# A change to a kernel

A Trainium2 kernel in raw Bass. Each change is traced through the code before it is run; then its result is given, and at the end why.

## The inputs

From the reference program:

~~~python
kernel_name = 'mk_gps_d2_gnn_r8_ede1a0'
~~~

The reference program's inputs, by name, type and shape:

~~~text
x: float32 [384, 1024]
src: int32 [12288]
dst: int32 [12288]
edge_type_5: int32 [12288]
L0_gnn_edge_type_weights: float32 [4]
L0_gnn_wq: float32 [1024, 1024]
L0_gnn_bq: float32 [1024]
L0_gnn_wk: float32 [1024, 1024]
L0_gnn_bk: float32 [1024]
L0_gnn_wv: float32 [1024, 1024]
L0_gnn_bv: float32 [1024]
L0_gnn_wiq: float32 [1024, 1024]
L0_gnn_biq: float32 [1024]
L0_gnn_wik: float32 [1024, 1024]
L0_gnn_bik: float32 [1024]
L0_gnn_wiv: float32 [1024, 1024]
L0_gnn_biv: float32 [1024]
L0_gnn_wo: float32 [1024, 1024]
L0_gnn_bo: float32 [1024]
L0_mix_beta: float32 [16]
L0_mix_Wq: float32 [1024, 1024]
L0_mix_bq: float32 [1024]
L0_mix_Wk: float32 [1024, 1024]
L0_mix_bk: float32 [1024]
L0_mix_Wv: float32 [1024, 1024]
L0_mix_bv: float32 [1024]
L0_mix_Wo: float32 [1024, 1024]
L0_mix_bo: float32 [1024]
L0_ffn_wqkv: float32 [24, 1024]
L0_ffn_w1: float32 [8, 704, 1024]
L0_ffn_w2: float32 [8, 1024, 352]
L1_gnn_W: float32 [1024, 1024]
L1_gnn_a: float32 [1, 2048]
L1_mix_W_Q: float32 [1024, 1024]
L1_mix_W_K: float32 [1024, 1024]
L1_mix_W_V: float32 [1024, 1024]
L1_mix_W_fc: float32 [1024, 1024]
L1_mix_gamma: float32 [1024]
L1_mix_beta: float32 [1024]
L1_ffn_centroids: float32 [8, 1024]
L1_ffn_w1: float32 [8, 1024, 512]
L1_ffn_b1: float32 [8, 512]
L1_ffn_w2: float32 [8, 512, 1024]
L1_ffn_b2: float32 [8, 1024]
L1_ffn_gamma: float32 [8, 1024]
L1_ffn_beta: float32 [8, 1024]
~~~

## The kernel

This version passes the check below. Parts that the changes do not touch are left out, as marked.

~~~python
from contextlib import ExitStack
import numpy as np
import concourse.bass as bass
from concourse import mybir
F32 = mybir.dt.float32
F16 = mybir.dt.float16
BF16 = mybir.dt.bfloat16
I32 = mybir.dt.int32
U32 = mybir.dt.uint32
ALU = mybir.AluOpType
ACT = mybir.ActivationFunctionType
AX = mybir.AxisListType
P = 128
N = 384
NB = N // P
D = 1024
KB = D // P
# ... lines 18 to 26 left out
NE = 8
# ... lines 28 to 39 left out
CAP = 128
LAST = F0 - 2 * P
ROUNDS = NB - 1
HC = CAP // 2
# ... lines 44 to 46 left out
PAIRS = NE // 2
DIRECT = 2
# ... lines 49 to 62 left out
T_Q = T_LN3 + 2 * NB
T_FE = T_Q + 8
D_W = NB - 1
D_FC = D_W + 2 * (NB - 1)
N_K = 2 * NB
N_V = N_K + 2 * NB
# ... lines 69 to 75 stand in the diff
        self.assigned = sem(tag + "assigned")
        self.ranked = sem(tag + "ranked")
        self.flagged = sem(tag + "flagged")
        self.slots = sem(tag + "slots")
        self.listed = sem(tag + "listed")
        self.rows_known = sem(tag + "rows_known")
# ... lines 82 to 85 left out
class PassSems:
    def __init__(self, sem, tag, kind, over):
        self.gathered = sem(tag + "gathered")
        self.weights = over and sem(tag + "weights")
        self.xt_ready = sem(tag + "xt_ready")
        self.xt_done = sem(tag + "xt_done")
# ... lines 92 to 113 left out
def program(nc, x, stream, c32, c16, cols_d, edges_d, erows_d, up0_d, dn0_d, wqkv_d, cent_d,
            bo_g, bo_m, a_lr, gam_d, bet_d, b2_d,
            xs, ys, yo, keys_d, w_lo, w_hi, n_lo, n_hi, out):
    with ExitStack() as ctx:
# ... lines 118 to 122 left out
        xr = sb("xr", [P, NB, D])
        xn = sb("xn", [P, NB, D])
        xnT = sb("xnT", [P, KB, N])
        Y = sb("Y", [P, 6, KB * N])
# ... lines 127 to 151 left out
        cent = sb("cent", [P, KB, NE])
        idx = sb("idx", [P, 48], U32)
        flag = sb("flag", [P, 2], I32)
        st = sb("st", [P, NB, 12])
        mv = sb("mv", [P, NB, 2])
# ... lines 157 to 160 left out
        rstd = sb("rstd", [P, NB])
# ... lines 162 to 164 left out
        tick = sb("tick", [P, 4 * NB])
        spw = sb("spw", [P, 4, 4])
        al = sb("al", [P, NB])
        ar = sb("ar", [P, NB])
        bank = [ctx.enter_context(nc.psum_tensor(f"bank{i}", [P, 512], F32)) for i in range(8)]
        ident = k32[:, 0:128]
# ... lines 171 to 173 left out
        ones = k32[:, 386:514]
# ... lines 175 to 179 left out
        iota = k16[:, 0:384]
        id16 = k16[:, 384:512]
        id384 = k16[:, 512:640]
        token = k16[:, 640:643]
# ... lines 184 to 187 left out
        def pair_banks(i):
            return ((0, 1), (3, 7))[i % 2]
        def YT(s):
            return Y[:, s, :].rearrange("p (k n) -> p k n", k=KB)
        def YN(s):
            return Y[:, s, :].rearrange("p (b d) -> p b d", b=NB)
        landed = [sem(f"landed{r}") for r in range(SLOTS)]
        chunk_used = sem("chunk_used")
# ... lines 196 to 202 left out
        xs_stored = sem("xs_stored")
        back_in = [sem(f"back_in{b}") for b in range(NB)]
        R0, R1 = RouteSems(sem, "r0_"), RouteSems(sem, "r1_")
        M0, M1s = PassSems(sem, "m0_", 0, False), PassSems(sem, "m1_", 1, False)
        O0, O1 = PassSems(sem, "o0_", 0, True), PassSems(sem, "o1_", 1, True)
        odd_gathered = sem("odd_gathered")
        upper_done = sem("upper_done")
# ... lines 210 to 212 left out
        dstep = sem("dstep")
# ... lines 214 to 217 left out
        act_input = sem("act_input")
        act_output = sem("act_output")
        pe_output = sem("pe_output")
        pe_input = sem("pe_input")
        xn_ready = sem("xn_ready")
        tp_ready = sem("tp_ready")
        t_evicted = sem("t_evicted")
# ... lines 225 to 255 left out
        x2_done = sem("x2_done")
# ... lines 257 to 259 left out
        zf_done = sem("zf_done")
        xh_ready = sem("xh_ready")
        feats_added = sem("feats_added")
        gates_ready = sem("gates_ready")
        turned_ready = sem("turned_ready")
# ... lines 265 to 275 left out
        S = G[:, 0:4 * NB * N].rearrange("p (u b n) -> p u b n", u=4, b=NB)
        PT = G[:, 4608:4608 + 4 * NB * N].rearrange("p (u b n) -> p u b n", u=4, b=NB)
        XgT = [Y[:, a, o:o + 1024].rearrange("p (k n) -> p k n", k=KB) for a, o in ((0, 0), (2, 1024))]
        Xg = Y[:, 0, 1024:2048]
# ... lines 280 to 286 left out
        kept_sums = [xnT[:].rearrange("p k n -> p (k n)").rearrange("p (a n) -> p a n", a=6),
                     Y[:, 3, :].rearrange("p (a n) -> p a n", a=6)]
        spread_T = [Y[:, 1, 1024:1024 + N], Y[:, 1, 2432:2432 + N]]
        back1 = Y[:, 4, :].rearrange("p (b d) -> p b d", b=NB)
        dnb = Y[0:LAST, 2, 0:1024]
        dnb_over = G[0:LAST, 8192:9216]
        slot = Y[:, 5, 0:1536].bitcast(F16).rearrange("p (b e n) -> p b e n", b=NB, e=NE)
        hslot = Y[:, 5, 0:768].bitcast(F16).rearrange("p (b e n) -> p b e n", b=NB, e=NE)
# ... lines 295 to 300 stand in the diff
        V1 = G[:, 4608:4608 + NB * 1040].rearrange("p (b a c) -> p b a c", b=NB, a=8)
        CET = G[:, 1040:1040 + NB * N].rearrange("p (b n) -> p b n", b=NB)
        eT = G[:, 2304:2304 + NB * N].rearrange("p (b n) -> p b n", b=NB)
        dg = G[:, 3456:3456 + NB * P].rearrange("p (b n) -> p b n", b=NB)
        rden = Y[:, 3, 0:2 * N].rearrange("p (q n) -> p q n", q=2)
        rsm = G[:, 3860:3860 + NB]
        rsi = G[:, 3864:3864 + NB]
        a_l = Y[:, 5, 0:1024]
# ... lines 309 to 319 left out
        Xgs = [Xg, g8[8]]
# ... lines 321 to 323 left out
        def _(sp):
            for b in range(NB):
                sp.dma_start(xr[:, b, :], x[b * P:(b + 1) * P, :]).then_inc(x_in[b], 16)
# ... lines 327 to 335 left out
            def load_keys(layer):
                for q in range(2):
                    sp.dma_start(rows[:, q, :].rearrange("p (t n) -> p t n", t=GT_),
                                 keys_d[bass.ds((layer + HG * q) * GT_, GT_), :].unsqueeze(0)
                                 .to_broadcast([P, GT_, P])).then_inc(key_rows_in, 16)
# ... lines 341 to 371 left out
            def next_up(e):
                for j in range(4):
                    sp.wait_ge(M0.up_used, 4 * e - 3 + j)
                    load_up(e, j)
            next_up(1)
            with sp.Fori(2, NE) as e:
                next_up(e)
                sp.wait_ge(M0.dn_used, e - 1)
                load_dn(e - 1)
            sp.wait_ge(M0.dn_used, NE - 1)
# ... lines 382 to 414 left out
            for r in range(5, 7):
                load_w2(0, r)
            load_b2(0)
            for r in range(SLOTS):
                sp.wait_ge(chunk_used, CH_F1 - 7 + r)
# ... lines 420 to 426 stand in the diff
            for i in range(2, PAIRS):
                for j in range(4):
                    sp.wait_ge(M1s.up_used, 4 * i - 7 + j)
                    for r in (j, 4 + j):
                        load_w1(i, r)
            for i in range(1, PAIRS):
                if i < PAIRS - 1:
                    for j in range(4):
                        sp.wait_ge(M1s.dn_used, 4 * i - 3 + j)
# ... lines 436 to 439 left out
            for half in range(2):
                for b in range(NB):
                    sp.wait_ge(y_ready, 3 * half + b + 1)
                    o = slice(half * 512, (half + 1) * 512)
                    sp.dma_start(out[b * P:(b + 1) * P, o], xr[:, b, o]).then_inc(stored, 16)
            sp.wait_ge(stored, 32 * NB)
        @block.gpsimd
        def _(pool):
# ... lines 448 to 492 left out
            pool.wait_ge(xn_ready, NB)
            for b in range(NB):
                pool.tensor_tensor(xr[:, b, :], xr[:, b, :], rows[:, 0, :], ALU.add).then_inc(bias_added, 1)
            pool.wait_ge(bias_added, NB)
            pool.dma_start(rows[:, 0, :], gam_d.to_broadcast([P, D])).then_inc(l1_rows_in, 16)
            pool.dma_start(rows[:, 1, :], bet_d.to_broadcast([P, D])).then_inc(l1_rows_in, 16)
            def gather(dst, src, col, done):
# ... lines 500 to 514 stand in the diff
                    pool.wait_ge(S.y_stored, 16 * turns - 16)
                for b in range(NB):
                    if b == (S is M0):
                        pool.wait_ge(S.y_stored, 16 * turns)
                    for c in range(choices):
                        gather(to[:, c * NB + b, :], ys[0:(turns - (S is M0 and b == 0)) * CAP, :], 8 + c * NB + b, back_in[b])
            def overflow(R, S, kind, choices, rounds, last):
                for v in range(rounds * NE):
# ... lines 523 to 532 left out
                    else:
# ... lines 534 to 536 left out
                        pool.dma_start(b2row, b2_d[e].to_broadcast([P, D])).then_inc(S.weights, 16)
                    gather(Xg, xs, 16 + v, S.gathered)
                pool.wait_ge(R.over_known, rounds + 1)
                for n in range(choices * NB):
                    pool.wait_ge(S.turn, rounds * NE + n + 1)
                    gather(Xg, yo[0:rounds * NE * CAP, :], last + n, S.back)
            def branch(R, layer):
                pool.wait_ge(R.flagged, 1)
                return pool.value_load(flag[0:1, layer:layer + 1])
            experts(R0, M0, NE)
            over0 = branch(R0, 0)
            give_back(R0, M0, 2, NE - 1, back)
            with pool.If(over0 > 0):
# ... lines 550 to 557 stand in the diff
            pool.wait_ge(M1s.up_used, 4 * (PAIRS - 1))
            give_back(R1, M1s, 1, PAIRS - DIRECT, back1)
            with pool.If(over1 > 0):
                overflow(R1, O1, 1, 1, ROUNDS1, 40)
        @block.scalar
        def _(act):
            step = Chain(act, astep)
            act.dma_start(ident, c32[:, 0:P]).then_inc(x_in[0], 16)
# ... lines 566 to 570 left out
            def store_block(src, b):
                act.dma_start(xs[b * P:(b + 1) * P, :], src[:, b, :]).then_inc(xs_stored, 16)
            def seed(n, b=0, z=NB):
                act.wait_ge(var_ready, n + 1)
                act.activation(lnv[:, b:z], ve[:, b:z], ACT.Sqrt).then_inc(rstd_seed, 1)
            def evict_half(first, b, i):
                act.wait_ge(tp_ready, first + 2 * b + i + 1)
                act.activation(xnT[:, 4 * i:4 * i + 4, b * P:(b + 1) * P],
                               bank[i][:].rearrange("p (k n) -> p k n", k=4), ACT.Copy).then_inc(t_evicted, 1)
# ... lines 580 to 583 left out
            for b in range(NB):
                for i in range(2):
                    n = 2 * b + i
                    act.wait_ge(tp_ready, n + 1)
                    act.activation(xnT[:, 4 * i:4 * i + 4, b * P:(b + 1) * P],
                                   bank[n % 4][:].rearrange("p (k n) -> p k n", k=4), ACT.Copy).then_inc(t_evicted, 1)
# ... lines 590 to 593 left out
            act.activation(spw[:, 2, :], spw[:, 1, :], ACT.Exp, scale=-1.0).then_inc(beta_exp, 1)
            act.wait_ge(act_input, EW)
            act.activation(spw[:, 1, :], spw[:, 3, :], ACT.Ln).then_inc(act_output, 1)
            act.dma_start(wqkv[:], wqkv_d).then_inc(biases_and_gates_in, 16)
            act.dma_start(cent[:], cent_d).then_inc(biases_and_gates_in, 16)
            def evict_T(layer, m):
# ... lines 600 to 607 left out
                act.wait_ge(chunk_used, layer * 8 + m + 1)
                act.activation(dst, bank[m % 2][:, 0:N], ACT.Identity, bias=bi, scale=sc).then_inc(t_evicted, 1)
# ... lines 610 to 627 left out
            act.dma_start(rows[:, 0, :], bo_g.to_broadcast([P, D])).then_inc(biases_and_gates_in, 16)
            act.dma_start(rows[:, 1, :], bo_m.to_broadcast([P, D])).then_inc(biases_and_gates_in, 16)
            act.wait_ge(mixs_ready, 8)
            with act.Fori(0, 2) as j:
                for m in range(KB):
                    act.wait_ge(chunk_used, CH_B + 8 * j + m + 1)
                    act.activation(Y[:, bass.ds(j, 1), m * N:(m + 1) * N].rearrange("p a n -> p (a n)"),
                                   bank[m % 2][:, 0:N], ACT.Identity,
                                   bias=sbias[:, bass.ds(j * 8 + 48 + m, 1)],
                                   scale=scale[:, bass.ds(j * 8 + 48 + m, 1)]).then_inc(t_evicted, 1)
# ... lines 638 to 672 left out
            def store_normed(b):
                act.wait_ge(xn_ready, NB + b + 1)
# ... lines 675 to 722 left out
            def act_experts(S):
# ... lines 724 to 740 left out
                for half in range(2):
                    act.activation(Xg[:, half * 512:(half + 1) * 512], bank[5 + half][:], ACT.Copy).then_inc(S.y_done, 1)
            def pair_rows_T(i):
                act.wait_ge(M1s.xt_ready, 2 * i + 1)
# ... lines 745 to 751 left out
                last.then_inc(M1s.xt_done, 1)
            def pair_hidden(i):
                act.wait_ge(M1s.ht_ready, i + 1)
# ... lines 755 to 760 left out
                last.then_inc(M1s.ht_done, 1)
            def next_b2(i):
                act.wait_ge(M1s.y_done, i)
# ... lines 764 to 777 left out
            def act_overflow(R, S, kind, layer, rounds):
                act.wait_ge(R.flagged, 1)
# ... lines 780 to 804 left out
            act.wait_ge(act_input, ZE)
            act.activation(eT[:], eT[:], ACT.Exp).then_inc(act_output, 1)
# ... lines 807 to 812 left out
            act.wait_ge(act_input, EL)
            act.activation(Y[:, 5, :], Y[:, 5, :], ACT.Exp).then_inc(act_output, 1)
            for m in range(KB):
                act.wait_ge(chunk_used, CH_L1 + 24 + m + 1)
                act.activation(YT(1)[:, m, :], bank[m % 2][:, 0:N], ACT.Sigmoid).then_inc(t_evicted, 1)
            def three_seeds(b):
                for n in range(7 + 3 * b, 10 + 3 * b):
                    seed(n, b, b + 1)
            def store_features(b):
                act.wait_ge(xh_ready, b + 1)
                store_block(YN(3), b)
            three_seeds(0)
            store_features(0)
            evict_block(TP0 + 4 * NB, 0)
# ... lines 827 to 837 stand in the diff
        def _(pe):
            def turn_block(base, normed_before, b):
                pe.wait_ge(xn_ready, normed_before + b + 1)
                for i in range(2):
                    pe.wait_ge(t_evicted, base + 2 * b + i - 1)
                    for k in range(4):
                        last = pe.transpose(bank[i][:, k * P:(k + 1) * P],
                                            xn[:, b, (4 * i + k) * P:(4 * i + k + 1) * P], ident)
                    last.then_inc(tp_ready, 1)
            def keep_busy(n, to):
                for _ in range(n):
                    pe.matmul(bank[to][:, 0:N], id16, iota, start=True, stop=True)
            def logits(base, W, n, b):
                pe.wait_ge(t_evicted, base + 2 * b + 2)
                for k in range(KB):
                    last = pe.matmul(bank[2][:, b * n:(b + 1) * n], xtok(k, b), W[:, k, :],
                                     start=(k == 0), stop=(k == KB - 1))
                if b == NB - 1:
                    last.then_inc(pe_output, 1)
# ... lines 857 to 868 left out
            def chunk_T(r, rhs, free, arrived, to):
                pe.wait_ge(landed[r], arrived)
                pe.wait_ge(t_evicted, free)
# ... lines 872 to 894 left out
            def xtok(k, b):
                return xnT[:, k, b * P:(b + 1) * P]
# ... lines 897 to 906 left out
            for b in range(NB):
                pe.wait_ge(xn_ready, b + 1)
                for i in range(2):
                    n = 2 * b + i
                    if n >= 4:
                        pe.wait_ge(t_evicted, n - 3)
# ... lines 913 to 915 left out
                    last.then_inc(tp_ready, 1)
            pe.wait_ge(t_evicted, T_A)
# ... lines 918 to 936 left out
            def scores(g):
# ... lines 938 to 940 left out
                for a in range(2):
                    o = slice(a * DH, (a + 1) * DH)
                    pe.matmul(bank[2 * (g % 2) + a][:, 0:N], Y[o, 0, p * N + b * P:p * N + (b + 1) * P],
                              Y[o, 1, p * N:(p + 1) * N], start=True, stop=True).then_inc(scores_ready, 1)
# ... lines 945 to 1005 left out
            def raw_logits(b, half):
                pe.wait_ge(t_evicted, T_LN2 + 2 * b + half + 1)
                to = bank[2][:, b * 24:(b + 1) * 24] if b < NB - 1 else bank[5][:, 0:24]
# ... lines 1009 to 1042 left out
            def list_rows(R, turns, of, spare):
                keep_busy(3, spare)
                for e in range(turns):
                    if e:
                        keep_busy(1, spare)
                    pe.wait_ge(R.slots, e + 1 if turns == NE else min(e, 1) + 1)
                    for b in range(NB):
                        last = pe.matmul(bank[3 if e == 0 else 4][:, e:e + 1], of(b, e), token[:, b:b + 1],
                                         start=(b == 0), stop=(b == NB - 1))
                    if e == 0 or e == turns - 1:
                        last.then_inc(R.listed, 1)
# ... lines 1054 to 1133 left out
            def down0(e):
                if isinstance(e, int) and e == NE - 1:
                    down(M0, e, 0, G, dnb_over, lambda j: pe.wait_ge(dn_last, 32), True)
# ... lines 1137 to 1139 left out
            def pe_overflow(R, S, kind, layer, rounds):
                pe.wait_ge(R.flagged, 1)
# ... lines 1142 to 1174 left out
            for b in range(NB):
                for half in range(2):
                    o = slice(half * 512, (half + 1) * 512)
                    if b == 0:
                        if half:
                            pe.wait_ge(M0.y_done, NE)
                        pe.matmul(last_sums[3 * half][:], late_T[:, 3 * P:4 * P], Yb[:, o], start=True, stop=False)
                        pe.wait_ge(M0.y_done, NE + half)
# ... lines 1183 to 1188 left out
            for b in range(NB):
                pe.wait_ge(t_evicted, T_LN3 + 2 * b + 2)
# ... lines 1191 to 1194 left out
            layer_N(0, xtok, arr(1), lambda half: pe.wait_ge(hkv_done, 2 * NB - 1 + half))
# ... lines 1196 to 1198 left out
            last.then_inc(pe_output, 1)
            layer_N(0, xtok, arr(2), lambda half: pe.wait_ge(hkv_done, N_K + 3 * half + 3))
# ... lines 1201 to 1223 left out
            def attend(a):
                pe.wait_ge(t_evicted, T_Q + a + 1)
# ... lines 1226 to 1247 left out
                        last = pe.matmul(bank[2 + 3 * half][:], attended(2 * (r % 4) + k), ring[:, r, k * 512:(k + 1) * 512],
                                         start=(r % 4 == 0 and k == 0), stop=(r % 4 == 3 and k == 1))
                last.then_inc(block_done, 1)
            def fc_block(b, half):
                block_rows(b, range(4 * half, 4 * half + 4), tok(2), 0, True, True, half)
            for half in range(2):
# ... lines 1254 to 1280 stand in the diff
                for h in range(2):
                    for k in range(4):
                        last = pe.transpose(bank[pair_banks(i)[h]][:, k * P:(k + 1) * P],
# ... lines 1284 to 1295 stand in the diff
                            pe.wait_ge(landed[r], 16 * (CH_F1 // 8 + i))
                    elif j == 0:
                        pe.wait_ge(dn_in, 32 * (NE - 1) + 16 * SLOTS)
                    for k in range(2):
                        for a in range(2):
                            last = pe.matmul(bank[2][a * HC:(a + 1) * HC, :],
                                             XgT[i % 2][:, 2 * j + k, a * HC:(a + 1) * HC], w1_of[i][4 * a + j][:, k * 512:(k + 1) * 512],
                                             start=(j == 0 and k == 0), stop=(j == 3 and k == 1),
                                             skip_group_check=True)
                    last.then_inc(M1s.up_used, 1)
            def down_pair(i):
# ... lines 1307 to 1312 stand in the diff
                        pe.wait_ge(quarter_in[j], 16 * NE + 32 * i + 32)
                        for k in range(2):
                            for a in range(2):
                                last = pe.matmul(bank[5 + half][a * HC:(a + 1) * HC, :],
                                                 hT[:, 2 * kk + k, a * HC:(a + 1) * HC],
                                                 w2_of[i][4 * a + j][:, k * 512:(k + 1) * 512],
# ... lines 1319 to 1331 stand in the diff
                last = pe.matmul(sums[3 * half + b][:], spread_T[n][:, b * P:(b + 1) * P], Yp[:, o:o + 512],
                                 start=(n == 0), stop=(n == DIRECT - 1), skip_group_check=True)
                if n == DIRECT - 1:
                    last.then_inc(spread_done, 1)
            pe.wait_ge(M1s.y_done, PAIRS - 1)
            for m in range(6):
                if m == 5:
                    pe.wait_ge(M1s.ht_done, PAIRS)
                spread(0, m // 3, m % 3, Yb)
            down_pair(PAIRS - 1)
            for half in range(2):
                pe.wait_ge(M1s.y_done, PAIRS + half)
# ... lines 1344 to 1347 left out
        def _(v):
            step = Chain(v, dstep)
            tt, ts, stt = v.tensor_tensor, v.tensor_scalar, v.scalar_tensor_tensor
            def half_stats(src, b, half):
                return v.bn_stats(st[:, b, 6 * half:6 * half + 6], src[:, b, half * 512:(half + 1) * 512])
            def aggregate(b):
                step(v.bn_aggr(mv[:, b, :], st[:, b, :]))
            def rstd_of(n, b=0, z=NB):
                ts(ve[:, b:z], mv[:, b:z, 1], EPS, None, ALU.add).then_inc(var_ready, 1)
# ... lines 1357 to 1376 left out
            def normalise_block(dst, src, b, done):
                ts(dst[:, b, :], src[:, b, :], mv[:, b, 0:1], rstd[:, b:b + 1],
                   ALU.subtract, ALU.mult).then_inc(done, 1)
# ... lines 1380 to 1382 left out
            rstds(0, xr, lambda b: v.wait_ge(x_in[b], 16 if b else 32))
            normalise(xn, xr, xn_ready)
            def dedup(layer, q):
# ... lines 1386 to 1388 left out
                elif q == 0:
                    v.wait_ge(key_rows_in, 32 * layer)
# ... lines 1391 to 1404 left out
                ts(ridx[:, g8], spot[:, 1, :], beyond, None, ALU.add).then_inc(spots_ready, 1)
# ... lines 1406 to 1413 left out
            ts(spw[:, 3, :], spw[:, 2, :], 1.0, None, ALU.add).then_inc(act_input, 1)
# ... lines 1415 to 1423 left out
            v.wait_ge(act_input, EW)
            v.wait_ge(act_output, EW)
# ... lines 1426 to 1437 left out
            with v.Fori(0, 2) as s:
                step.enter(s, 7)
                v.wait_ge(t_evicted, 8 * s + T_A + 8)
                z = Y[:, bass.ds(s, 1), :].rearrange("p a n -> p (a n)")
                stt(tmp[0], z, -1.0, z, ALU.mult, ALU.min).then_inc(sp_in, 1)
                dedups(s + 1)
                v.wait_ge(sp_out, 2 * s + 1)
                ts(tmp[0], tmp[1], 1.0, None, ALU.add).then_inc(sp_in, 1)
# ... lines 1446 to 1490 left out
            def weigh(g):
# ... lines 1492 to 1495 left out
                for u in (q, q + 1):
                    ts(S[:, u, b, :], S[:, u, b, :], rinv[:, u, b:b + 1], None, ALU.mult).then_inc(normed, 1)
# ... lines 1498 to 1516 left out
            def small(a, n):
                return w[:, a:a + n]
# ... lines 1519 to 1528 left out
            gat = small(72, 24)
            gat3 = gat.rearrange("p (b e) -> p b e", b=NB)
            m1, m2, i1, dlt = small(3, 3), small(6, 3), small(9, 3), small(0, 3)
            eq = small(96, 24)
            eq3 = eq.rearrange("p (b e) -> p b e", b=NB)
            oh1 = small(120, 24).rearrange("p (b e) -> p b e", b=NB)
# ... lines 1535 to 1539 left out
            def first_max(l3, mx, dst, i1=i1, a=0, z=NB):
                n = slice(8 * a, 8 * z)
                mx_, i1_, e3, d = mx[:, a:z], i1[:, a:z], eq3[:, a:z], dst[:, a:z]
                step(v.tensor_reduce(mx_, l3[:, a:z], AX.X, ALU.max))
                step(tt(e3, l3[:, a:z], bc(mx_, z - a), ALU.is_equal))
                step(stt(eq[:, n], eq[:, n], -100.0, k32[:, 514 + 8 * a:514 + 8 * z], ALU.mult, ALU.add))
                step(v.tensor_reduce(i1_, e3, AX.X, ALU.min))
                step(stt(d, iota8[:, a:z], -100.0, bc(i1_, z - a), ALU.add, ALU.is_equal))
            def route_logits(a, z, arrived):
                v.wait_ge(pe_output, arrived)
                for b in range(a, z):
                    raw = bank[2][:, b * 24:(b + 1) * 24] if b < NB - 1 else bank[5][:, 0:24]
# ... lines 1552 to 1559 left out
                tt(pr3[:, n], pr3[:, n], m24[:, n].unsqueeze(2).to_broadcast([P, 8 * (z - a), NE]), ALU.subtract)\
                    .then_inc(act_input, 1)
            def route_choice(a, z, exps):
                v.wait_ge(act_output, exps)
# ... lines 1564 to 1585 left out
            for b in range(NB):
# ... lines 1587 to 1597 left out
                if b == 0:
                    v.wait_ge(pe_output, SUMS)
# ... lines 1600 to 1604 left out
            A3 = small(168, 24).rearrange("p (b e) -> p b e", b=NB)
            rank, posm, posr, rowid = small(600, 24), small(624, 24), small(648, 24), small(672, 24)
            inr, ohk, t24 = small(696, 24), small(720, 24), small(744, 24)
            dest, kept, sc, sco = small(768, 6), small(774, 6), small(780, 6), small(786, 6)
            cmax = small(792, 1)
            g7, h7 = small(812, 3), small(815, 3)
            def b3(t):
                return t.rearrange("p (b e) -> p b e", b=NB)
            def one_hot_slots(e, where):
                for b in range(NB):
                    last = ts(slot[:, b, e, :], iota[:, 1:CAP + 1], where[:, b * 8 + e:b * 8 + e + 1], None, ALU.is_equal)
                return last
# ... lines 1617 to 1641 stand in the diff
                step(v.tensor_reduce(kept[:, 3 * c:3 * c + 3], b3(ohk), AX.X, ALU.add))
                step(v.tensor_reduce(dest[:, 3 * c:3 * c + 3], b3(t24), AX.X, ALU.add))
                step(tt(out_[:, 3 * c:3 * c + 3], kept[:, 3 * c:3 * c + 3], score, ALU.mult))
            def half_slots(a, z):
                return tt(hslot[:, :, a:z, :],
                          iota[:, 1:HC + 1].unsqueeze(1).unsqueeze(1).to_broadcast([P, NB, z - a, HC]),
                          b3(posm)[:, :, a:z].unsqueeze(3).to_broadcast([P, NB, z - a, HC]), ALU.is_equal)
            def scores(R, ohs, ss, cap, base):
# ... lines 1650 to 1658 left out
                v.tensor_copy(idx[:, 8:8 + n], dest[:, 0:n]).then_inc(R.dest_known, 1)
            def v_hidden(S, v_, kind, chain):
                if kind == 0:
                    v.wait_ge(S.sig_done, v_ + 1)
                    chain(tt(hid[:, 0:F0], sg, bank[2][:, 0:F0], ALU.mult))
                    tt(hid[:, 0:F0], hid[:, 0:F0], bank[3][:, 0:F0], ALU.mult).then_inc(S.h_ready, 1)
                    v.wait_ge(S.ht_ready, v_ + 1)
                    v.tensor_copy(hT[:, 0:2, :].rearrange("p f n -> p (f n)"), bank[4][:, 0:2 * P])
                    v.tensor_copy(hT[0:LAST, 2, :], bank[4][0:LAST, 2 * P:3 * P]).then_inc(S.ht_done, 1)
                else:
                    v.wait_ge(S.up_used, 4 * v_ + 4)
                    v.tensor_copy(hid, bank[2][:]).then_inc(S.h_ready, 1)
# ... lines 1671 to 1679 left out
            def v_experts():
                v_hidden(M0, 0, 0, step)
                v.wait_ge(turned_ready, 1)
# ... lines 1683 to 1687 left out
            def v_rows_T(i):
                v.wait_ge(M1s.xt_ready, 2 * i + 2)
                for k in range(4):
                    for a in range(2):
                        g = 8 * (2 * i + a) + 4 + k
                        last = ts(XgT[i % 2][:, 4 + k, a * HC:(a + 1) * HC],
                                  bank[pair_banks(i)[1]][:, k * P + a * HC:k * P + (a + 1) * HC],
                                  cols[:, C_GAM + g:C_GAM + g + 1], cols[:, C_BET + g:C_BET + g + 1], ALU.mult, ALU.add)
                last.then_inc(upper_done, 1)
# ... lines 1697 to 1705 stand in the diff
                    v_output(M1s, i - 1, b2_arrived, i > 1)
                    if i == 1:
                        v_rows_T(3)
                v.wait_ge(feats_added, NB)
                for b in range(NB):
                    v.wait_ge(back_in[b], 48)
                    step(stt(xr[:, b, :], back1[:, b, :], sc[:, b:b + 1], xr[:, b, :], ALU.mult, ALU.add))
                b2_arrived(PAIRS - 1)
                for half in range(2):
                    v.wait_ge(M1s.dn_used, 4 * PAIRS - 1 + half)
                    o = slice(half * 512, (half + 1) * 512)
                    tt(Xg[:, o], bank[5 + half][:], b2row[:, o], ALU.add).then_inc(M1s.y_done, 1)
# ... lines 1718 to 1721 left out
            def v_overflow(R, S, kind, layer, choices, cap, rounds, over_col):
# ... lines 1723 to 1725 left out
                with v.If(over > 0):
                    v.wait_ge(spread_done, 6 * kind + 6)
                    chain(keep_sums(kind, lambda bank_, kept_: v.tensor_copy(kept_, bank_)))
                    for r in range(rounds):
# ... lines 1730 to 1736 left out
                        v.tensor_copy(idx[:, 16 + 8 * r:24 + 8 * r], bank[3 + r][:, 0:8]).then_inc(R.over_known, 1)
# ... lines 1738 to 1749 left out
                    v.tensor_copy(idx[:, over_col:over_col + n], dest[:, 0:n]).then_inc(R.over_known, 1)
                    v.memset(tick[:, 0:1], 0.0).then_inc(S.turn, 1)
                    with v.Fori(0, rounds) as r:
                        with v.Fori(0, NE) as e:
# ... lines 1754 to 1761 left out
                            v.memset(tick[:, 0:1], 0.0).then_inc(S.turn, 1)
                            if kind == 0:
                                chain.leave(rounds * NE)
                    for m in range(n):
# ... lines 1766 to 1768 left out
                        stt(xr[:, b, :], Xg, sco[:, m:m + 1], xr[:, b, :], ALU.mult, ALU.add).then_inc(S.turn, 1)
# ... lines 1770 to 1773 left out
            tt(A16, oh1, oh2, ALU.add).then_inc(R0.assigned, 1)
            step(tt(A3, oh1, oh2, ALU.add))
            tt(dlt, m2, m1, ALU.subtract).then_inc(act_input, 1)
            route(R0, CAP)
            v.wait_ge(act_output, G2)
# ... lines 1779 to 1791 left out
            v.memset(tick[:, 0:1], 0.0).then_inc(gates_ready, 1)
            v_experts()
            v_overflow(R0, O0, 0, 0, 2, CAP, ROUNDS, 32)
            for b in range(NB):
# ... lines 1796 to 1800 left out
                for half in range(2):
                    v.wait_ge(spread_done, 2 * b + half + 1)
                    d = xr[:, b, half * 512:(half + 1) * 512]
                    tt(d, d, last_sums[3 * half + b][:], ALU.add).then_inc(x2_done, 1)
                for half in range(2):
                    v.wait_ge(x2_done, 2 * b + half + 1)
# ... lines 1807 to 1822 left out
            v.wait_ge(pe_output, ALBC)
# ... lines 1824 to 1826 left out
            stt(eT[:], CET[:], 0.1, CET[:], ALU.mult, ALU.min).then_inc(act_input, 1)
            v.wait_ge(act_output, ZE)
# ... lines 1829 to 1843 left out
            ts(Y[:, 5, :], Y[:, 4, :], 0.0, None, ALU.min).then_inc(act_input, 1)
            for a in range(8):
                v.wait_ge(product_ready, PR_KV + a + 1)
                tt(kvbd[:, a, :], bank[a % 2][:, 0:P], bd, ALU.mult)
                ts(ksbd[:, a, :], bd, bank[a % 2][:, P:P + 1], None, ALU.mult).then_inc(product_taken, 1)
            v.wait_ge(act_output, EL)
# ... lines 1850 to 1855 stand in the diff
                step(ts(r_, bank[5 + 2 * (a % 2)][:, 0:N], 1e-8, None, ALU.add))
# ... lines 1857 to 1862 stand in the diff
                        v.wait_ge(block_done, D_FC + 2 * b + half + 1)
                    else:
                        v.wait_ge(chunk_used, CH_L1 + 36 + 4 * half)
                    o = slice(half * 512, (half + 1) * 512)
                    tt(z3[:, b, o], bank[2 + 3 * half + b][:], xn[:, b, o], ALU.add).then_inc(zf_done, 1)
                    v.wait_ge(zf_done, 2 * b + half + 1)
                    step(half_stats(z3, b, half))
                aggregate(b)
# ... lines 1871 to 1899 stand in the diff
            v_pairs()
            v_overflow(R1, O1, 1, 1, 1, HC, ROUNDS1, 40)
            for half in range(2):
                for b in range(NB):
                    v.wait_ge(spread_done, 6 + 3 * half + b + 1)
                    d = xr[:, b, half * 512:(half + 1) * 512]
                    stt(d, sums[3 * half + b][:], m1[:, b:b + 1], d, ALU.mult, ALU.add).then_inc(y_ready, 1)
# ... lines 1907 to 1930 left out
def constants():
    f = np.float32
    part, col = np.arange(P)[:, None], np.arange(P)[None, :]
    ident = (part == col).astype(f)
# ... lines 1935 to 1942 left out
    token = np.arange(N).reshape(NB, P).T
# ... lines 1944 to 1949 left out
    I = {k: np.asarray(a) for k, a in inputs.items()}
# ... lines 1951 to 1984 left out
~~~

## The check

Each version is built for the chip and then run in the instruction-level simulator with its race detector on. The run must end, and the outputs must be finite and agree with the reference within bounds. A version can fail by a data race, a semaphore race, a deadlock, NaN or inf, wrong values, a read of memory that it has not written, or a refusal by the build. The simulator fills memory that was never written with NaN and refuses most reads of bytes that still belong to an earlier tile. The race detector takes semaphore waits and drains, with what follows from them, as order. Queue order serves between TensorE's matmuls and transposes, except in the row-tile case below; on another engine it does not order a compute instruction's write after an earlier compute instruction's read, whatever the distance. It also counts as data races, when nothing orders them, two engines on one PSUM bank and 32-partition quadrant, reads included; two matmuls from different row tiles of one tiling mode into one bank and quadrant; and two Pool instructions in which different Q7 cores both read or both write the same 16 partitions, the cores being counted from each operand's start partition. A wait on an engine's compute instruction covers its earlier compute instructions. Most reads of SBUF or PSUM bytes last written under another tensor's name are refused, padding included.

## Change 1, to the kernel above

~~~diff
--- before.py
+++ after.py
@@ -69,7 +69,7 @@
 PR_KV = 2 * NB
 PR_NUM = PR_KV + 8
 EW, GL, GM, G2, ZE, EL, AF = range(1, 8)
-SUMS, MIXED, MIXED2, ALBC, AFF = range(1, 6)
+SUMS, MIXED, MIXED2, ALBC, CSUM, AFF, AFF2 = range(1, 8)
 DIAG, CETS = range(1, 3)
 class RouteSems:
     def __init__(self, sem, tag):
@@ -295,6 +295,8 @@
         back = Y[:, 3:5, :].rearrange("p a (c d) -> p (a c) d", c=NB)
         w = Y[:, 1, :]
         small_sums = w[:, 824:848]
+        cent_sums, aff_sums = w[:, 944:952], w[:, 952:960]
+        first_pair = Y[:, 1, 2432:2432 + N].rearrange("p (b n) -> p b n", b=NB)
         A16 = w[:, 800:812].bitcast(F16).rearrange("p (b e) -> p b e", b=NB)
         kvbd = G[:, 0:1024].rearrange("p (a c) -> p a c", a=8)
         ksbd = G[:, 7776:8800].rearrange("p (a c) -> p a c", a=8)
@@ -420,7 +422,7 @@
                 load_w1(1, r)
             sp.wait_ge(xn_ready, 4 * NB)
             load_w2(0, 7)
-            sp.wait_ge(M1s.gathered, 16)
+            sp.wait_ge(M1s.xt_ready, 2)
             sp.wait_ge(odd_gathered, 16)
             for r in range(SLOTS):
                 load_w2(1, r)
@@ -500,15 +502,20 @@
                 pool.indirect_dma_start(dst, None, src, bass.IndirectOffsetOnAxis(ap=idx[:, col:col + 1], axis=0))\
                     .then_inc(done, 16)
             def experts(R, S, turns):
-                places = [Xg] if S is M0 else Xgs
-                n = len(places)
                 for e in range(turns):
                     pool.wait_ge(R.rows_known, 1 if e == 0 else 2)
                     if e == 0:
-                        pool.wait_ge(xs_stored, 48 if S is M0 else 96)
-                    elif e >= n:
-                        pool.wait_ge(S.xt_ready, 2 * (e - n + 1))
-                    gather(places[e % n], xs, e, S.gathered if e % n == 0 else odd_gathered)
+                        pool.wait_ge(xs_stored, 48)
+                    else:
+                        pool.wait_ge(S.xt_ready, 2 * e)
+                    gather(Xg, xs, e, S.gathered)
+            def pairs():
+                pool.wait_ge(R1.rows_known, 1)
+                pool.wait_ge(xs_stored, 96)
+                for i in range(1, PAIRS):
+                    if i > 2:
+                        pool.wait_ge(M1s.xt_ready, 2 * i - 2)
+                    gather(Xgs[i % 2], xs, i, odd_gathered if i % 2 else M1s.gathered)
             def give_back(R, S, choices, turns, to):
                 pool.wait_ge(R.dest_known, 1)
                 if S is M0:
@@ -550,8 +557,8 @@
                 overflow(R0, O0, 0, 2, ROUNDS, 32)
             pool.wait_ge(xn_ready, 3 * NB)
             pool.dma_start(Y[:, 5, 0:2048], a_lr.to_broadcast([P, 2 * D])).then_inc(l1_rows_in, 16)
-            experts(R1, M1s, PAIRS)
-            pool.wait_ge(xh_ready, NB)
+            pairs()
+            pool.wait_ge(xn_ready, 4 * NB)
             for b in range(NB):
                 pool.tensor_tensor(xr[:, b, :], xr[:, b, :], xn[:, b, :], ALU.add).then_inc(feats_added, 1)
             over1 = branch(R1, 1)
@@ -827,11 +834,13 @@
             three_seeds(1)
             store_features(1)
             evict_block(TP0 + 4 * NB, 1)
-            three_seeds(2)
+            seed(13, 2, 3)
             evict_block(TP0 + 4 * NB, 2)
+            seed(14, 2, 3)
+            seed(15, 2, 3)
             store_features(2)
             act.wait_ge(act_input, AF)
-            act.activation(w[:, 24:48], w[:, 216:240], ACT.Sigmoid).then_inc(act_output, 1)
+            act.activation(w[:, 3:6], w[:, 24:27], ACT.Sigmoid).then_inc(act_output, 1)
             act_pairs()
             act_overflow(R1, O1, 1, 1, ROUNDS1)
         @block.tensor
@@ -1254,27 +1263,70 @@
                 fc_first_block(half)
             for half in range(2):
                 fc_block(1, half)
-            turn_block(T_FE, 3 * NB, 0)
+            def turn_features(half, b):
+                pe.wait_ge(x2_done, 2 * NB + 2 * b + half + 1)
+                pe.wait_ge(t_evicted, T_FE + 2 * b + half - 1)
+                for k in range(4):
+                    last = pe.transpose(bank[half][:, k * P:(k + 1) * P],
+                                        xr[:, b, (4 * half + k) * P:(4 * half + k + 1) * P], ident)
+                last.then_inc(tp_ready, 1)
+            def affinities(b, half):
+                pe.wait_ge(t_evicted, T_FE + 2 * b + half + 1)
+                to = bank[2][:, b * NE:(b + 1) * NE] if b < NB - 1 else bank[5][:, 0:NE]
+                for k in range(4 * half, 4 * half + 4):
+                    last = pe.matmul(to, xtok(k, b), cent[:, k, :], start=(k == 0), stop=(k == KB - 1))
+                if half and b:
+                    last.then_inc(pe_output, 1)
+            pe.wait_ge(zf_done, 2)
+            pe.matmul(bank[5][:, NE:2 * NE], ones, cent_sums, start=True, stop=True).then_inc(pe_output, 1)
+            for half in range(2):
+                turn_features(half, 0)
             fc_block(2, 0)
-            pe.wait_ge(zf_done, 2)
-            logits(T_FE, cent, NE, 0)
+            for half in range(2):
+                affinities(0, half)
             fc_block(2, 1)
-            for b in range(1, NB):
-                turn_block(T_FE, 3 * NB, b)
-                logits(T_FE, cent, NE, b)
+            for half in range(2):
+                turn_features(half, 1)
+            for half in range(2):
+                affinities(1, half)
+            keep_busy(6, 7)
+            for half in range(2):
+                turn_features(half, 2)
+            for half in range(2):
+                affinities(2, half)
+            keep_busy(10, 7)
             rank_rows(R1)
+            keep_busy(8, 7)
             def pair_slots(b, i):
                 return hslot[:, b, 2 * i:2 * i + 2, :].rearrange("p e n -> p (e n)")
-            list_rows(R1, PAIRS, pair_slots, 7)
-            for n in range(DIRECT):
+            def select_first_pair(half):
+                for k in range(4):
+                    for b in range(NB):
+                        last = pe.matmul(bank[pair_banks(0)[half]][:, k * P:(k + 1) * P],
+                                         YN(3)[:, b, (4 * half + k) * P:(4 * half + k + 1) * P], first_pair[:, b, :],
+                                         start=(b == 0), stop=(b == NB - 1))
+                last.then_inc(M1s.xt_ready, 1)
+            pe.wait_ge(R1.slots, 1)
+            pe.wait_ge(xh_ready, NB)
+            select_first_pair(0)
+            pe.wait_ge(R1.slots, 2)
+            for i in range(1, PAIRS):
                 for b in range(NB):
-                    last = pe.matmul(bank[5 + n][:, b * P:(b + 1) * P], pair_slots(b, PAIRS - DIRECT + n), id16,
-                                     start=True, stop=True)
-                last.then_inc(turned_ready, 1)
+                    last = pe.matmul(bank[4][:, i:i + 1], pair_slots(b, i), token[:, b:b + 1],
+                                     start=(b == 0), stop=(b == NB - 1))
+            last.then_inc(R1.listed, 1)
+            select_first_pair(1)
+            def turn_slots():
+                for n in range(DIRECT):
+                    for b in range(NB):
+                        last = pe.matmul(bank[5 + n][:, b * P:(b + 1) * P], pair_slots(b, PAIRS - DIRECT + n), id16,
+                                         start=True, stop=True)
+                    last.then_inc(turned_ready, 1)
             def turn_pair_rows(i):
-                pe.wait_ge(odd_gathered if i % 2 else M1s.gathered, 16 * (i // 2) + 16)
-                if i == 1:
-                    pe.wait_ge(R1.rows_known, 2)
+                if i % 2:
+                    pe.wait_ge(odd_gathered, 16 * (i // 2) + 16)
+                else:
+                    pe.wait_ge(M1s.gathered, 16 * (i // 2))
                 if i >= 2:
                     pe.wait_ge(M1s.xt_done, i - 1)
                     pe.wait_ge(upper_done, i - 1)
@@ -1284,12 +1336,14 @@
                                             Xgs[i % 2][:, (4 * h + k) * P:(4 * h + k + 1) * P], ident)
                     last.then_inc(M1s.xt_ready, 1)
             def up_pair(i):
-                pe.wait_ge(M1s.xt_done, i + 1)
-                pe.wait_ge(upper_done, i + 1)
                 if i:
                     pe.wait_ge(M1s.h_ready, i)
                 for j in range(4):
-                    if i == 0 and j == 2:
+                    if j == 0:
+                        pe.wait_ge(M1s.xt_done, i + 1)
+                    if j == 2:
+                        pe.wait_ge(upper_done, i + 1)
+                    if i == 0 and j == 3:
                         turn_pair_rows(1)
                     if i:
                         for r in (j, 4 + j):
@@ -1307,6 +1361,8 @@
                 pe.wait_ge(M1s.ht_done, i + 1)
                 if i:
                     pe.wait_ge(M1s.y_done, i)
+                else:
+                    pe.wait_ge(upper_done, 3)
                 for kk in range(2):
                     for half in range(2):
                         j = 2 * kk + half
@@ -1319,13 +1375,14 @@
                                                  start=(kk == 0 and k == 0), stop=(kk == 1 and k == 1),
                                                  skip_group_check=True)
                         last.then_inc(M1s.dn_used, 1)
-            turn_pair_rows(0)
             for i in range(PAIRS):
                 up_pair(i)
                 if i:
                     down_pair(i - 1)
                 if i + 2 < PAIRS:
                     turn_pair_rows(i + 2)
+                if i == 0:
+                    turn_slots()
                 turn_hidden(M1s, i, 1)
             def spread(n, half, b, Yp):
                 o = half * 512
@@ -1617,25 +1674,17 @@
             def route(R, cap):
                 v.wait_ge(R.ranked, 1)
                 step(stt(posm, bank[2][:, 96:120], 1.0, small(168, 24), ALU.add, ALU.mult))
-                if R is R0:
-                    one_hot_slots(0, posm).then_inc(R.slots, 1)
-                else:
-                    half_slots(0, 2).then_inc(R.slots, 1)
+                one_hot_slots(0, posm).then_inc(R.slots, 1)
                 v.tensor_copy(rank, bank[2][:, 96:120])
                 v.tensor_reduce(cmax, bank[2][:, 120:128], AX.X, ALU.max)
                 v.wait_ge(R.listed, 1)
                 v.tensor_copy(idx[:, 0:1], bank[3][:, 0:1]).then_inc(R.rows_known, 1)
-                if R is R0:
-                    for e in range(1, NE):
-                        one_hot_slots(e, posm).then_inc(R.slots, 1)
-                else:
-                    half_slots(2, NE).then_inc(R.slots, 1)
+                for e in range(1, NE):
+                    one_hot_slots(e, posm).then_inc(R.slots, 1)
                 v.wait_ge(R.listed, 2)
-                n = NE if R is R0 else PAIRS
-                v.tensor_copy(idx[:, 1:n], bank[4][:, 1:n]).then_inc(R.rows_known, 1)
+                v.tensor_copy(idx[:, 1:NE], bank[4][:, 1:NE]).then_inc(R.rows_known, 1)
                 step(ts(cmax, cmax, float(cap), None, ALU.is_gt))
-                layer = 0 if R is R0 else 1
-                v.tensor_copy(flag[:, layer:layer + 1], cmax).then_inc(R.flagged, 1)
+                v.tensor_copy(flag[:, 0:1], cmax).then_inc(R.flagged, 1)
             def rows_back(oh, rows_, c, score, out_):
                 step(tt(b3(ohk), oh, b3(inr), ALU.mult))
                 step(tt(t24, ohk, rows_, ALU.mult))
@@ -1697,9 +1746,6 @@
             def v_pairs():
                 def b2_arrived(i):
                     v.wait_ge(b2_in, 32 * i + 32)
-                for i in range(2):
-                    v_rows_T(i)
-                v_hidden(M1s, 0, 1, step)
                 v_rows_T(2)
                 for i in range(1, PAIRS):
                     v_hidden(M1s, i, 1, step)
@@ -1850,6 +1896,8 @@
             xf = xr[:].rearrange("p b d -> p (b d)")
             step(stt(xf, Y[:, 4, :], 0.0, xf, ALU.max, ALU.add))
             step(stt(xf, Y[:, 5, :], -1.0, xf, ALU.add, ALU.add))
+            step(v.tensor_reduce(cent_sums, cent[:].rearrange("p k n -> p n k"), AX.X, ALU.add))
+            step(ts(cent_sums, cent_sums, -1.0, None, ALU.mult))
             for a in range(8):
                 v.wait_ge(product_ready, PR_NUM + a + 1)
                 r_ = rden[:, a % 2, :]
@@ -1857,6 +1905,34 @@
                 step(v.reciprocal(r_, r_))
                 tt(YT(2)[:, a, :], bank[4 + 2 * (a % 2)][:, 0:N], r_, ALU.mult).then_inc(product_taken, 1)
             z3, xh = YN(3), YN(3)
+            root, both = al, ar
+            aff = small(216, 24)
+            aff3 = aff.rearrange("p (b e) -> p b e", b=NB)
+            def normalise_features(b):
+                ts(xn[:, b, :], xr[:, b, :], mv[:, b, 0:1], root[:, b:b + 1], ALU.subtract, ALU.mult).then_inc(xn_ready, 1)
+            def first_choice():
+                v.wait_ge(pe_output, AFF2)
+                for b in range(NB):
+                    raw = bank[2][:, b * NE:(b + 1) * NE] if b < NB - 1 else bank[5][:, 0:NE]
+                    last = stt(aff3[:, b], aff_sums, mv[:, b, 0:1], raw, ALU.mult, ALU.add)
+                step(last)
+                first_max(aff3, small(204, 3), oh1)
+                v.tensor_copy(A16, oh1).then_inc(R1.assigned, 1)
+                step(v.tensor_copy(A3, oh1))
+            def route_pairs():
+                v.wait_ge(R1.ranked, 1)
+                step(stt(posm, bank[2][:, 96:120], 1.0, small(168, 24), ALU.add, ALU.mult))
+                tt(first_pair.rearrange("p b (e n) -> p b e n", e=2),
+                   iota[:, 1:HC + 1].unsqueeze(1).unsqueeze(1).to_broadcast([P, NB, 2, HC]),
+                   b3(posm)[:, :, 0:2].unsqueeze(3).to_broadcast([P, NB, 2, HC]), ALU.is_equal).then_inc(R1.slots, 1)
+                half_slots(2, NE).then_inc(R1.slots, 1)
+                v.tensor_copy(rank, bank[2][:, 96:120])
+                step(v.tensor_reduce(cmax, bank[2][:, 120:128], AX.X, ALU.max))
+                step(ts(cmax, cmax, float(HC), None, ALU.is_gt))
+                v.tensor_copy(flag[:, 1:2], cmax)
+                v.wait_ge(R1.listed, 1)
+                v.tensor_copy(idx[:, 1:PAIRS], bank[4][:, 1:PAIRS]).then_inc(R1.rows_known, 1)
+                v.memset(tick[:, 0:1], 0.0).then_inc(R1.flagged, 1)
             for b in range(NB):
                 for half in range(2):
                     if b < NB - 1:
@@ -1871,29 +1947,38 @@
                 ts(ve[:, b:b + 1], mv[:, b:b + 1, 1], EPS, None, ALU.add).then_inc(var_ready, 1)
                 step(stt(z3[:, b, :], z3[:, b, :], mv[:, b, 0:1], rows[:, 0, :], ALU.subtract, ALU.mult))
                 rstd_from(7 + 3 * b, b, b + 1)
-                step(stt(xr[:, b, :], z3[:, b, :], rstd[:, b:b + 1], xr[:, b, :], ALU.mult, ALU.add))
-                half_stats(xr, b, 0)
-                step(half_stats(xr, b, 1))
+                for half in range(2):
+                    o = slice(half * 512, (half + 1) * 512)
+                    stt(xr[:, b, o], z3[:, b, o], rstd[:, b:b + 1], xr[:, b, o], ALU.mult, ALU.add).then_inc(x2_done, 1)
+                for half in range(2):
+                    v.wait_ge(x2_done, 2 * NB + 2 * b + half + 1)
+                    last = half_stats(xr, b, half)
+                step(last)
                 aggregate(b)
                 rstd_of(8 + 3 * b, b, b + 1)
-                normalise_block(xn, xr, b, xn_ready)
                 step(stt(ve[:, b:b + 1], rstd[:, b:b + 1], rstd[:, b:b + 1], mv[:, b, 1:2], ALU.mult, ALU.mult))
                 ts(ve[:, b:b + 1], ve[:, b:b + 1], EPS, None, ALU.add).then_inc(var_ready, 1)
+                step(v.tensor_copy(root[:, b:b + 1], rstd[:, b:b + 1]))
+                if b == NB - 1:
+                    first_choice()
                 rstd_from(9 + 3 * b, b, b + 1)
-                v.wait_ge(xn_ready, 3 * NB + b + 1)
-                ts(xh[:, b, :], xn[:, b, :], rstd[:, b:b + 1], None, ALU.mult).then_inc(xh_ready, 1)
-            v.wait_ge(pe_output, AFF)
-            v.tensor_copy(small(216, 24), bank[2][:, 0:24]).then_inc(act_input, 1)
-            v.wait_ge(act_input, AF)
-            aff = small(216, 24).rearrange("p (b e) -> p b e", b=NB)
-            first_max(aff, small(204, 3), oh1)
-            v.tensor_copy(A16, oh1).then_inc(R1.assigned, 1)
-            step(v.tensor_copy(A3, oh1))
-            route(R1, HC)
+                step(tt(both[:, b:b + 1], rstd[:, b:b + 1], root[:, b:b + 1], ALU.mult))
+                ts(xh[:, b, :], xr[:, b, :], mv[:, b, 0:1], both[:, b:b + 1], ALU.subtract, ALU.mult).then_inc(xh_ready, 1)
+                if b < NB - 1:
+                    normalise_features(b)
+                if b == 1:
+                    v.wait_ge(pe_output, CSUM)
+                    step(v.tensor_copy(aff_sums, bank[5][:, NE:2 * NE]))
+            route_pairs()
+            normalise_features(NB - 1)
+            step(tt(gat, small(120, 24), aff, ALU.mult))
+            step(v.tensor_reduce(small(204, 3), gat3, AX.X, ALU.add))
+            tt(small(24, 3), small(204, 3), root[:], ALU.mult).then_inc(act_input, 1)
+            v_rows_T(0)
             v.wait_ge(act_output, AF)
-            step(tt(gat, small(120, 24), small(24, 24), ALU.mult))
-            step(v.tensor_reduce(m1, gat3, AX.X, ALU.add))
             scores(R1, [oh1], [m1], HC, hbase)
+            v_rows_T(1)
+            v_hidden(M1s, 0, 1, step)
             for n in range(DIRECT):
                 v.wait_ge(turned_ready, n + 2)
                 v.tensor_copy(spread_T[n], bank[5 + n][:, 0:N])
~~~

### Trace

1. The hunks in order.
 - Constants: `CSUM`=5, `AFF`=6, `AFF2`=7 on `pe_output`.
 - Views in `Y` slot 1: `cent_sums` = `w[:, 944:952]`, `aff_sums` = `w[:, 952:960]`, `first_pair` = `Y[:, 1, 2432:2816]`.
 - SP: the w2 load waits for `M1s.xt_ready` 2 in place of `M1s.gathered` 16.
 - Pool: `experts` serves only M0. `pairs()` gathers pairs 1 to 3, and the feature add waits for `xn_ready` 12.
 - Scalar: the three last seeds are spread out. The final Sigmoid reads `w[:, 24:27]` and writes `w[:, 3:6]`.
 - Tensor: features are turned from `xr`. There are half-wise affinities in banks 2 and 5, a column sum in bank 5, pair 0 is selected by matmul, and `turn_slots` moves later.
 - Vector: `route` is for R0 only. `cent_sums` is computed before the numerator loop. `first_choice`, `route_pairs`, the factored normalisation, and moved `v_rows_T` and `v_hidden` calls follow.

2. `pe_output` counts. `ALBC` is 4. The added ones-matmul gives 5, `if half and b` gives 6 at b=1 and 7 at b=2. `CSUM`=5 and `AFF2`=7 agree with that. `act_input` reaches `AF`=7 by the new multiply into `small(24, 3)`, which takes the place of the old copy. This closes.

3. `M1s.xt_ready`. `select_first_pair(0)` and `(1)` give 1 and 2; pairs 1, 2 and 3 give 4, 6 and 8. Pool gathers pair 1 into `Xgs[1]` and pair 2 into `Xgs[0]`. For i=3 it waits for 4, the turn of pair 1 that frees `Xgs[1]`. PE waits for `odd_gathered` 16 at i=1, `M1s.gathered` 16 at i=2 and `odd_gathered` 32 at i=3. The SP line for `odd_gathered` 16 stays satisfiable. No cycle appears here.

4. `R1.listed` now gets one increment and `route_pairs` waits for 1. `R1.slots` gets 1 from `first_pair` and 2 from `half_slots(2, NE)`; PE waits for 1 and then 2. `R1.rows_known` reaches 1 and `pairs()` waits for 1. These close.

5. `x2_done`. Layer 0 leaves 2*NB = 6. Block b adds one per half, and both `turn_features` and the statistics wait for `2 * NB + 2 * b + half + 1`, hence 7 and 8 for b=0 and 11 and 12 for b=2. The xn write no longer feeds PE, and Pool waits for `xn_ready` 12, raised by `normalise_features(NB - 1)`. Vector's earlier reads of `xr` for block 2 lie before that instruction, and a wait on an engine's compute instruction covers its earlier compute instructions. This closes.

6. Algebra of the affinity. Raw is x·cent and `aff_sums` is minus the column sum of cent. Thus `aff_sums * mean + raw` is (x − mean)·cent, and the chosen value is scaled by `root` afterwards. A positive per-token scale leaves the argmax alone. `cent_sums` sums over k within a partition and the ones-matmul sums across partitions. Bank 5 columns 8:16 are read at b=1, after `CSUM`, and the later bank 5 affinities use columns 0:8. The formula is sound, provided `cent_sums` survives until the matmul.

7. Who else owns `w[:, 944:952]` at that time? `w = Y[:, 1, :]`, and `YT(1)` is the same slot viewed as 8 chunks of N=384. Chunk 2 covers columns 768 to 1151, so columns 944:952 are tokens 176 to 183 of chunk 2. Scalar writes that chunk in layer 1:
 `act.wait_ge(chunk_used, CH_L1 + 24 + m + 1)` and `act.activation(YT(1)[:, m, :], bank[m % 2][:, 0:N], ACT.Sigmoid).then_inc(t_evicted, 1)`.
 Those increments carry `t_evicted` from `T_Q` to `T_Q + 8`. `attend(a)` waits for `T_Q + a + 1`, so these chunks are the queries of the attention.

8. Does a wait order Vector's new write against the Sigmoid for m=2? Vector's order is: eight products with `product_ready` up to `PR_KV + 8`, then `v.wait_ge(act_output, EL)`, two `stt` on `xf`, then `step(v.tensor_reduce(cent_sums, ...))` and `step(ts(cent_sums, cent_sums, -1.0, ...))`. On Scalar the EL Exp stands before the Sigmoid loop, so `act_output` = `EL` says nothing of Sigmoid m=2. The `step` chain orders only Vector with itself. The first numerator wait, `PR_NUM + 1`, comes after both writes.

9. Could the `PR_KV` products carry the order indirectly? They use `bank[a % 2]`, as the query projection does, and the PE body between them is left out. If the products come first, the projection and its Sigmoid follow, with nothing holding them until Vector's reduce ends. Vector and Scalar then write the same bytes unordered. `attend`'s own wait `T_Q + a + 1` per chunk fits that order; were the queries all evicted before the products, it would be redundant.
 If the projection came first, bank reuse would place the Sigmoid before the reduce. Then the queries of 8 tokens would be overwritten by centroid sums before `attend(2)` reads them. Its output banks 4 and 5 are those of a=0, which Vector frees only after the reduce. Values would be wrong. Neither order is clean.

10. A second effect under the first order: when the Sigmoid lands after the reduce, PE's `pe.matmul(bank[5][:, NE:2 * NE], ones, cent_sums, ...)` reads query values, so `aff_sums` is wrong as well. The PE wait `zf_done` 2 does not protect the bytes from that overwrite.

11. Remaining new views. `aff_sums` is written at b=1, after `zf_done` work that follows all numerators, so the queries are dead. `first_pair` shares bytes with `spread_T[1]`. `select_first_pair(1)` reads it and raises `xt_ready` 2, for which `v_rows_T(0)` waits before the spread copy. Both close.

12. Forecast. The counts balance and no hang shows. The write of `cent_sums` into a live `YT(1)` chunk is a fault in either PE order. With the products ahead of the query projection, as `attend`'s waits suggest, it is met first as an unordered write by Vector and Scalar on `Y[:, 1, 944:952]`, a data race. Wrong values are the alternative.

Verdict before the run: it fails with a data race (chance of passing: 6 in 100).

### Result

The version failed with a data race.

~~~text
RaceCondition: Single-core race (core 0)
WRITE(Y) without proper synchronization with prior op WRITE(Y) which is DVE instruction #747, but this WRITE is only synchronized with DVE instructions through #743.
Prior Instruction I-7475 : DVE TensorScalarPtr wait:S[dstep]>=241 out=[dt.float32@Y_set+4016:[[18432, 128], [1, 8]]] in=[dt.float32@Y_set+4016:[[18432, 128], [1, 8]], -1] op0=AluOpType.mult reverse0=False op1=AluOpType.bypass reverse1=False apply_transpose=False is_tensor_scalar_addr=False is_scalar_tensor_tensor=False is_tensor_tensor_scan=False negate_second_output=False  update:S[dstep]++1
Current Instruction I-3015 : ACT Activation wait:S[chunk_used]>=115 out=[dt.float32@Y_set+3840:[[18432, 128], [1, 384]]] in=[dt.float32@bank0_set:[[512, 128], [1, 384]], 0, 1, 0] func=ActivationFunctionType.Sigmoid  update:S[t_evicted]++1
~~~

## Trying a fix

Steps 7 to 9 found it: I-7475, DVE #747, negates `cent_sums`; I-3015 is the Sigmoid into that `YT(1)` chunk. Compute it after the last `PR_NUM` wait. Likewise, `keep_busy(6, 7)` precedes Vector's block-2 read of bank 7; bank 6 is already read by then.

~~~diff
--- before.py
+++ after.py
@@ -1290,5 +1290,5 @@
             for half in range(2):
                 affinities(1, half)
-            keep_busy(6, 7)
+            keep_busy(6, 6)
             for half in range(2):
                 turn_features(half, 2)
@@ -1897,6 +1897,4 @@
             step(stt(xf, Y[:, 4, :], 0.0, xf, ALU.max, ALU.add))
             step(stt(xf, Y[:, 5, :], -1.0, xf, ALU.add, ALU.add))
-            step(v.tensor_reduce(cent_sums, cent[:].rearrange("p k n -> p n k"), AX.X, ALU.add))
-            step(ts(cent_sums, cent_sums, -1.0, None, ALU.mult))
             for a in range(8):
                 v.wait_ge(product_ready, PR_NUM + a + 1)
@@ -1905,4 +1903,6 @@
                 step(v.reciprocal(r_, r_))
                 tt(YT(2)[:, a, :], bank[4 + 2 * (a % 2)][:, 0:N], r_, ALU.mult).then_inc(product_taken, 1)
+            step(v.tensor_reduce(cent_sums, cent[:].rearrange("p k n -> p n k"), AX.X, ALU.add))
+            step(ts(cent_sums, cent_sums, -1.0, None, ALU.mult))
             z3, xh = YN(3), YN(3)
             root, both = al, ar
~~~

The last numerator wait puts every query write and read before the sums, and `zf_done` 2 still follows them for PE. No count changes. Bank 6 held block 1, half 1, which Vector reads before the `x2_done` 10 that PE awaits, so the filler matmuls are ordered there. The remaining risk is a further fault in the many reordered normalisation and pair steps, some of them beside left-out lines. Chance of passing: 70 in 100.

The patched version passed the check.

The run confirms that the two moved lines and the changed filler bank pass together; neither hunk was tested alone, and the patched version was not run on a chip. The patch cures both overlaps. It gives up computing `cent_sums` ahead of the numerator loop. That the last numerator wait covers every query read rests on `attend`'s left-out body. Deleting the filler call would also free bank 7.

## Why change 1 failed

The rule that decides the case is the check's: writes of two engines to the same bytes need semaphore waits or drains that order them. Before the change no printed Vector line wrote in these columns while the queries were live.

The second fault falls under the check's rule for one PSUM bank and quadrant, reads included. `keep_busy(6, 7)` was held only by waits of block 1, while Vector still had to read `bank[2 + 3 * half + b]` at b=2, half=1. Before the change, the printed fillers to bank 7 stood in `list_rows`, after `rank_rows(R1)`, and so after that read. A filler that lands before the read also replaces the block-2 sums in bank 7. No message reports this fault; it is inferred from the code.

A chip is exposed too: the Trainium skill's overview page says that engines synchronise only through semaphores. A Sigmoid landing last corrupts the sums, and the reverse order corrupts queries. Its PSUM page makes the bank 7 overlap an error.

The trace in hindsight. The forecast before the first run was right, and by the real cause. Steps 7 and 8 decided it, and they hold: the columns lie in chunk 2, and `EL` orders nothing after it on Scalar. The counts of steps 2 and 5 hold as well.

Step 9 rested on the left-out PE body and guessed the order; the message settles it, since the Sigmoid is checked after the Vector write. Step 10's wrong `aff_sums` is likely, not run, and the patched version no longer has it.

The trace missed `keep_busy(6, 7)`. Step 1 passes over it within the Tensor hunk, and no step tests it against Vector's later read of bank 7.

To carry over. When a change puts scratch into a region with several views, compute its columns in every view live at that point and find the wait that covers the other engine's accesses. Test a filler matmul's bank in the same way against the last pending read of it.
